# A change to a kernel

A Trainium2 kernel in raw Bass. Each change is traced through the code before it is run; then its result is given, and at the end why.

## The inputs

From the reference program:

~~~python
kernel_name = 'mk_vit_tower_cls_d1_tok_img1024_r4_28602a'
~~~

The reference program's inputs, by name, type and shape:

~~~text
x: float32 [8, 512, 256, 4]
cls_tok: float32 [1, 1, 256]
L0_tok_weight: float32 [256, 4]
L0_tok_weighted_sum: float32 [256, 256]
L0_attn_WQ: float32 [256, 256]
L0_attn_WK: float32 [256, 256]
L0_attn_WV: float32 [256, 256]
L0_attn_WO: float32 [256, 256]
L0_ffn_router_w: float32 [256, 8]
L0_ffn_router_b: float32 [8]
L0_ffn_w1: float32 [8, 256, 64]
L0_ffn_w2: float32 [8, 64, 1024]
L0_ffn_lin2_w: float32 [1024, 256]
L0_ffn_lin2_b: float32 [256]
~~~

## The kernel

This version passes the check below. Parts that the changes do not touch are left out, as marked.

~~~python
from contextlib import ExitStack
import concourse.bass as bass
from concourse import mybir
ALU = mybir.AluOpType
ACT = mybir.ActivationFunctionType
AX_X = mybir.AxisListType.X
F32 = mybir.dt.float32
BF16 = mybir.dt.bfloat16
P = 128
B, S, IN, DD = 8, 512, 256, 4
D, NH, DK = 256, 16, 16
NE, RK, F = 8, 64, 1024
NT = S // P
KX = IN * DD // P
HT = D // P
NC = NE * RK // P
NF = F // P
# ... lines 18 to 22 left out
STACK = DK * len(Q_PART)
MAX_UNITS = [(qt, h, n) for qt, n in ((0, 4), (1, 2), (2, 1), (3, 1)) for h in range(0, NH, n)]
EXP_UNITS = [[(j, 1) for j in range(4)], [(j, 1) for j in range(4)], [(0, 2), (2, 2)], [(0, 4)]]
N_EXP = 4 * sum(len(u) for u in EXP_UNITS)
S_CLS, S_MAX, S_MT, S_EXP = 0, 1, 1 + len(MAX_UNITS), 2 + len(MAX_UNITS)
S_USES = S_EXP + N_EXP
MAX_FROM = 1
SLOTS = 3
# ... lines 31 to 62 stand in the diff
BODY_USES = len(BODY_ORDER)
assert BODY_USES % SLOTS == 0 and S_USES % SLOTS == 0
OFFSET = {"pro": {u: n for n, u in enumerate(PRO_ORDER)},
          "body": {u: n + len(PRO_ORDER) for n, u in enumerate(BODY_ORDER)},
          "last": {u: n + len(PRO_ORDER) for n, u in enumerate(LAST_ORDER)},
# ... lines 68 to 72 left out
def first(b):
    return isinstance(b, int) and b == 0
# ... lines 75 to 83 left out
class Steps:
    def __init__(self, eng, sem):
        self.eng, self.sem, self.base, self.n = eng, sem, 0, 0
    def __call__(self, ins):
        self.n += 1
        ins.then_inc(self.sem, 1)
# ... lines 90 to 96 left out
def build(nc, x, cls_tok, weight, wsum, WQ, WK, WV, WO, rw, rb, w1, w2, lw, lb, out):
    ctx = ExitStack()
    with ctx:
        def sb(name, shape, dt=F32):
            return ctx.enter_context(nc.sbuf_tensor(name, shape, dt))
        def sem(name):
            return ctx.enter_context(nc.semaphore(name))
        bank = [ctx.enter_context(nc.psum_tensor(f"bank{i}", [P, 512], F32)) for i in range(8)]
        scratch = nc.dram_tensor("qk_parts", (3, 4 * P, S), BF16, kind="Internal").ap()
        ident = sb("ident", [P, P])
# ... lines 107 to 116 left out
        wtok = sb("wtok", [P, KX, D])
        wq = sb("wq", [P, HT, 2 * D])
        wv = sb("wv", [P, HT, D])
        wo = sb("wo", [P, HT, D])
        rw_sb = sb("rw_sb", [P, HT, NE])
        rb_sb = sb("rb_sb", [P, NE])
        w1_sb = sb("w1_sb", [P, HT, NE * RK])
# ... lines 124 to 130 left out
        xT = sb("xT", [P, 4, 4 * P])
        hn = sb("hn", [P, NT, D])
        hc = sb("hc", [P, NT, D])
        x1 = sb("x1", [P, NT, D])
        x1b = sb("x1b", [P, NT, D])
        z = sb("z", [P, NT, D])
        zT = sb("zT", [P, HT, S])
        aT = sb("aT", [P, HT, S])
        stats = sb("stats", [P, NT, 6])
# ... lines 140 to 143 left out
        parts = sb("parts", [P, 3, 4, S], BF16)
        qs = sb("qs", [P, NH, S], BF16)
        ks = sb("ks", [P, NH, S], BF16)
        va = sb("va", [P, NT, NH, 2 * DK])
# ... lines 148 to 151 left out
        mT = sb("mT", [P, S], BF16)
        pcls = sb("pcls", [P, NT, NH])
        ocls = sb("ocls", [P, NT, NH, DK + 1])
        pt = sb("pt", [P, 2, 4, S])
        ot = sb("ot", [P, 2, S])
# ... lines 157 to 162 stand in the diff
        cmp1 = sb("cmp1", [P, NT, NE, NE])
        cmp2 = sb("cmp2", [P, NT, NE, NE])
        rank = sb("rank", [P, NT, NE])
        mw = sb("mw", [P, NT, NE])
        tm = sb("tm", [P, 2, NE * RK])
        tT = sb("tT", [P, NC, S])
        g = sb("g", [P, 3, S])
# ... lines 170 to 173 left out
        rest = tm
# ... lines 175 to 187 left out
        z_ready = sem("z_ready")
        first_ready, second_ready, third_ready = sem("first_ready"), sem("second_ready"), sem("third_ready")
# ... lines 190 to 207 left out
        def written(eng, part, name, b):
            ps, full, free, k = d_at(part, name, b)
            eng.wait_ge(full, k + 1)
            return ps, free
        def taken(eng, part, name, b):
            ps, full, free, k = d_at(part, name, b)
            eng.wait_ge(free, k + 1)
        def scored(eng, n, b):
            ps, full, free, k = s_at(n, b)
            eng.wait_ge(full, k + 1)
            return ps, free
        def score_taken(eng, n, b):
            ps, full, free, k = s_at(n, b)
            eng.wait_ge(free, k + 1)
        block = ctx.enter_context(nc.Block())
        @block.sync
        def _(sp):
# ... lines 225 to 230 left out
            def stack(b):
                wait(sp, scr_r, 2 * len(Q_PART) * 16 * b)
                for p, ready in enumerate((first_ready, second_ready, third_ready)):
                    sp.wait_ge(ready, 4 * b + 4)
                    sp.dma_start(scratch[p].rearrange("(a r) t -> r a t", r=P), parts[:, p, :, :]).then_inc(scr_w, 16)
# ... lines 236 to 249 left out
            sp.dma_start(hc[:, 0, :], cls_tok[0].broadcast_to([P, D])).then_inc(cls_in, 16)
            load_x(0, 0)
            load_x(0, 1)
            sp.dma_start(wq[:, :, 0:D], WQ.rearrange("(k p) n -> p k n", p=P)).then_inc(attn_w, 16)
            sp.dma_start(wq[:, :, D:2 * D], WK.rearrange("(k p) n -> p k n", p=P)).then_inc(attn_w, 16)
            sp.dma_start(wv[:, :, :], WV.rearrange("(k p) n -> p k n", p=P)).then_inc(attn_w, 16)
            sp.dma_start(wo[:, :, :], WO.rearrange("(k p) n -> p k n", p=P)).then_inc(attn_w, 16)
            sp.dma_start(rw_sb[:, :, :], rw.rearrange("(k p) n -> p k n", p=P)).then_inc(ffn_in, 16)
            sp.dma_start(rb_sb[:, :], rb.rearrange("(a n) -> a n", a=1).broadcast_to([P, NE])).then_inc(ffn_in, 16)
            for k in range(HT):
                sp.dma_start(w1_sb[:, k, :].rearrange("p (e r) -> p e r", r=RK),
                             w1[:, k * P:(k + 1) * P, :].rearrange("e p r -> p e r")).then_inc(ffn_in, 16)
            sp.dma_start(bias[:, :], lb.rearrange("(a n) -> a n", a=1).broadcast_to([P, D])).then_inc(last_bias, 16)
# ... lines 263 to 287 left out
        def _(pool):
# ... lines 289 to 327 left out
            def third_parts(b, tiles):
                for j in tiles:
                    pool.wait_ge(second_ready, 4 * b + j + 1)
                    if j == 0:
                        wait(pool, scr_w, 48 * b)
                    G.tensor_tensor(parts[:, 2, j, :], rest[:, j % 2, :], parts[:, 1, j, :], ALU.subtract).then_inc(third_ready, 1)
            def cls_values(b):
                pool.wait_ge(pcls_ready, b + 1)
                if first(b):
                    pool.wait_ge(vcls_ready, 2)
                wait(pool, num_ready, 4 * b)
                G.tensor_tensor(ocls[:, :, :, :],
                                pcls[:, :, :].rearrange("p t (h a) -> p t h a", a=1).broadcast_to([P, NT, NH, DK + 1]),
# ... lines 341 to 347 stand in the diff
                G.tensor_tensor(x1b[:, 0:tiles, :], x1[:, 0:tiles, :],
                                bias[:, :].rearrange("p (a d) -> p a d", a=1).broadcast_to([P, tiles, D]),
                                ALU.add).then_inc(x1b_ready, 1)
            rsqrt(0, 1)
            rsqrt(1, NT)
# ... lines 353 to 370 left out
        def _(act):
            A = nc.scalar
            def copy(part, name, b, dst, src):
                ps, free = written(act, part, name, b)
                A.activation(dst, src(ps), ACT.Copy).then_inc(free, 1)
            def first_part(part, b, nb, i):
                if i == 0:
                    wait(act, scr_w, 48 * nb)
                ps, free = written(act, part, ("qk", i), b)
# ... lines 380 to 413 stand in the diff
                        wait(act, lin_full, b)
                    else:
                        act.wait_ge(g_used, (NF - 1) * b + f - 2)
                    ps, free = written(act, part, ("w2", f), b)
                    A.activation(g[:, f % 3, 0:n], ps[:, 0:n], ACT.Gelu).then_inc(free, 1)
            def exps(b, c):
# ... lines 420 to 423 left out
                    wait(act, pv_used, (CHUNKS - 4) * b + (NT - 1) * q + kt + 1)
                n = S - P * (c % NT)
                for u, j, w in units_of(c):
                    ps, free = scored(act, u, b)
                    A.activation(pt[:, c % 2, j:j + w, 0:n], ps[:, 0:w * n].rearrange("p (h n) -> p h n", h=w),
# ... lines 429 to 435 stand in the diff
                gelus(part, b, n)
                act.wait_ge(cs_ready, b + 1)
                wait(act, ocls_ready, b)
                A.activation(pcls[:, :, :], cs[:, :, :], ACT.Exp, scale=DK ** -0.5).then_inc(pcls_ready, 1)
                for c in range(CHUNKS):
                    exps(b, c)
                tail(part, b, b + 1, new, NT)
            for i in range(HT):
# ... lines 444 to 457 left out
        def _(dve):
            V = nc.vector
            step = Steps(dve, dve_step)
            def layer_norm(n, src, tiles, meanwhile=None):
                even, odd = stats[:, 0:tiles, 0:3], stats[:, 0:tiles, 3:6]
                mean, dif, var = mv[:, 0, 0:tiles], mv[:, 1, 0:tiles], mv[:, 2, 0:tiles]
                V.tensor_tensor(mean, even[:, :, 1], odd[:, :, 1], ALU.add)
                V.tensor_tensor(dif, even[:, :, 1], odd[:, :, 1], ALU.subtract)
                step(V.tensor_tensor(var, even[:, :, 2], odd[:, :, 2], ALU.add))
                V.tensor_scalar(mean, mean, 0.5, None, ALU.mult)
                V.tensor_scalar(var, var, 1.0 / D, EPS, ALU.mult, ALU.add)
                step(V.scalar_tensor_tensor(out=dif, in0=dif, scalar=0.25, in1=dif, op0=ALU.mult, op1=ALU.mult))
                V.tensor_tensor(veps[:, 0:tiles], var, dif, ALU.add).then_inc(var_ready, 1)
                if meanwhile:
                    meanwhile()
                dve.wait_ge(rstd_ready, n + 1)
                for t in range(tiles):
                    ins = V.tensor_scalar(z[:, t, :], src[:, t, :], mv[:, 0, t:t + 1], rstd[:, t:t + 1], ALU.subtract, ALU.mult)
                ins.then_inc(z_ready, 1)
            def copy(part, name, b, dst, src):
                ps, free = written(dve, part, name, b)
                V.tensor_copy(dst, src(ps)).then_inc(free, 1)
            def take_x(part, b, t, half):
                copy(part, ("xt", t, half), b, xT[:, 2 * (t % 2) + half, :], lambda ps: ps[:, :])
            def take_h(part, b, t):
                if part != "pro" and t == 0:
                    dve.wait_ge(hc_ready, b + 1)
                copy(part, ("tok", t), b, hn[:, t, :], lambda ps: ps[:, 0:D])
                taken(dve, part, ("tok", t), b)
                step(V.bn_stats(stats[:, t, :], hn[:, t, :]))
            def split(part, b, nb, j):
                dve.wait_ge(first_ready, 4 * nb + j + 1)
# ... lines 490 to 497 stand in the diff
            def normalise(part, b, q):
                if q == 0:
                    dve.wait_ge(ocls_ready, b + 1)
                ps, free = written(dve, part, ("bt", q), b)
                group = ps[:, :].rearrange("p (t h d) -> p t h d", t=NT, h=4)
                wait(dve, at_ready, 4 * b + q)
                V.tensor_tensor(num[:, :, :, :], group[:, :, :, 0:DK + 1], ocls[:, :, 4 * q:4 * q + 4, :], ALU.add).then_inc(free, 1)
                taken(dve, part, ("bt", q), b)
                V.reciprocal(rden[:, :, :], num[:, :, :, DK]).then_inc(num_ready, 1)
                dve.wait_ge(num_ready, 4 * b + q + 1)
                o = at[:, :, 4 * DK * q:4 * DK * (q + 1)].rearrange("p t (h d) -> p t h d", h=4)
                r = rden[:, :, :].rearrange("p t (h a) -> p t h a", a=1).broadcast_to([P, NT, 4, DK])
# ... lines 510 to 516 stand in the diff
                bias_lg = rb_sb[:, :].rearrange("p (a e) -> p a e", a=1).broadcast_to([P, tiles, NE])
                if first(j):
                    dve.wait_ge(ffn_in, 64)
                step(V.tensor_tensor(own_lg, logits, bias_lg, ALU.add))
                step(V.tensor_reduce(lmax[:, 0:tiles], own_lg, AX_X, ALU.max))
                V.tensor_tensor(own_lg, own_lg, over_experts(lmax), ALU.subtract).then_inc(free, 1)
                dve.wait_ge(lexp, j + 1)
                step(V.tensor_reduce(lsum[:, 0:tiles], own_lg, AX_X, ALU.add))
# ... lines 525 to 533 left out
                step(V.tensor_tensor(eq, eq, low, ALU.mult))
                step(V.tensor_tensor(gt, gt, eq, ALU.add))
                step(V.tensor_reduce(rank[:, 0:tiles, :], gt, AX_X, ALU.add))
                step(V.scalar_tensor_tensor(out=mw[:, 0:tiles, :], in0=rank[:, 0:tiles, :], scalar=2.0,
# ... lines 538 to 563 stand in the diff
                if new:
                    dve.wait_ge(third_ready, 4 * j + 4)
                router(part, b, j, tiles)
                for t in range(tiles):
                    if t >= 2:
                        written(dve, part, ("tt", t - 2), b)
                    ps, free = written(dve, part, ("w1", t), b)
                    V.tensor_tensor(tm[:, t % 2, :].rearrange("p (e r) -> p e r", r=RK), ps[:, :].rearrange("p (e r) -> p e r", r=RK),
                                    mw[:, t, :].rearrange("p (e a) -> p e a", a=1).broadcast_to([P, NE, RK]), ALU.mult).then_inc(free, 1)
            def finish(b, tiles):
                dve.wait_ge(lin_full, b + 1)
                dve.wait_ge(x1b_ready, b + 1)
                for t in range(tiles):
                    V.tensor_tensor(x1b[:, t, :], bank[3 + t // 2][:, D * (t % 2):D * (t % 2 + 1)], x1b[:, t, :], ALU.add).then_inc(out_ready, 1)
            def maxima(b):
                ps, free = scored(dve, S_CLS, b)
                wait(dve, pcls_ready, b)
                V.tensor_copy(cs[:, :, :], ps[:, 0:NT * NH].rearrange("p (t h) -> p t h", h=NH)).then_inc(free, 1)
                for i, (qt, h, w) in enumerate(MAX_UNITS):
                    n = P * (qt + 1)
                    ps, free = scored(dve, S_MAX + i, b)
                    V.tensor_reduce(top[:, qt, h:h + w], ps[:, 0:w * n].rearrange("p (h n) -> p h n", h=w), AX_X, ALU.max).then_inc(free, 1)
# ... lines 586 to 594 left out
            def max_rows(b):
                ps, free = scored(dve, S_MT, b)
                V.tensor_copy(mT[STACK:P, :], ps[STACK:P, :]).then_inc(free, 1)
                score_taken(dve, S_MT, b)
                for q in range(4):
                    V.tensor_copy(qs[STACK:P, 4 * q:4 * q + 4, :],
                                  mT[STACK:P, :].rearrange("p (a t) -> p a t", a=1).broadcast_to([P - STACK, 4, S])).then_inc(qs_max, 1)
            def turn(part, b, tiles, new=True):
                maxima(b)
                max_rows(b)
# ... lines 605 to 629 stand in the diff
            V.tensor_copy(ks[STACK:P, :, :], select[STACK:P, :].rearrange("p (h a) -> p h a", a=1).broadcast_to([P - STACK, NH, S])).then_inc(stack_set, 1)
            taken(dve, "pro", ("wrep",), 0)
            for k in range(KX):
                ps, free = written(dve, "pro", ("wtok", k), 0)
                V.tensor_tensor(wtok[:, k, :], ps[:, 0:D], wrep, ALU.mult).then_inc(free, 1)
            taken(dve, "pro", ("ck",), 0)
            for ht in range(HT):
                ins = V.tensor_scalar(kblk[:, ht, :], headmask[:, ht, :], kc[:, ht:ht + 1], None, ALU.mult)
            ins.then_inc(kblk_ready, 1)
            taken(dve, "pro", ("cv",), 0)
            V.tensor_copy(at[:, 0, :].rearrange("p (h d) -> p h d", d=DK), vcls[:, :, 0:DK]).then_inc(vcls_ready, 1)
            for t in range(NT):
                take_x("pro", 0, t, 0)
# ... lines 643 to 648 stand in the diff
            per = step.n - before
            with dve.Fori(1, B - 1) as b:
                step.loop(b - 1, per)
                turn("body", b, NT)
# ... lines 653 to 656 left out
        def _(pe):
            T = nc.tensor
            def d_bank(part, name, b):
                ps, full, free, k = d_at(part, name, b)
                wait(pe, free, k)
                return ps, full
            def s_bank(n, b):
                ps, full, free, k = s_at(n, b)
                wait(pe, free, k)
                return ps, full
            def transpose_tiles(part, name, b, src, tiles):
                for ht in range(HT):
                    ps, full = d_bank(part, (name, ht), b)
                    for t in range(tiles):
                        ins = T.transpose(ps[:, t * P:(t + 1) * P], src[:, t, ht * P:(ht + 1) * P], ident[:, :])
                    ins.then_inc(full, 1)
            def xt(part, b, t, half):
                nb = 0 if part == "pro" else b + 1
                if half == 0:
                    pe.wait_ge(x_full[t % 2], 32 * nb + 16 * (t // 2) + 16)
                ps, full = d_bank(part, ("xt", t, half), b)
# ... lines 678 to 699 stand in the diff
                pe.wait_ge(ot_ready, 4 * b + q + 1)
                ps, full = d_bank(part, ("bt", q), b)
                for t in range(NT):
                    ins = T.transpose(ps[:, t * P:(t + 1) * P], ot[:, q % 2, t * P:(t + 1) * P], ident[:, :])
                ins.then_inc(full, 1)
# ... lines 705 to 712 stand in the diff
                for c in range(NC):
# ... lines 714 to 770 stand in the diff
                        taken(pe, tail_of(b)[0], ("tt", t), tail_of(b)[1])
                    if first(b):
                        pe.wait_ge(ffn_w, 32)
                ps, full = d_bank(part, ("w2", f), b)
                for c in range(NC):
                    ins = T.matmul(ps[:, 0:n], w2_sb[:, c, f * P:(f + 1) * P], tT[:, c, 0:n], start=(c == 0), stop=(c == NC - 1),
                                   skip_group_check=True)
                    if c < NC - 1:
                        between()
                ins.then_inc(full, 1)
                between()
            def ffn_out(part, b, f, n, between=lambda: None):
                taken(pe, part, ("w2", f), b)
                if f == 0:
                    wait(pe, ot_ready, 4 * b)
                for t in range(n // P):
                    ins = T.matmul(bank[3 + t // 2][:, D * (t % 2):D * (t % 2 + 1)], g[:, f % 3, t * P:(t + 1) * P], lw_sb[:, f, :],
                                   start=(f == 0 and t % 2 == 0), stop=(f == NF - 1), skip_group_check=True)
                    if t < n // P - 1:
                        between()
                ins.then_inc(g_used if f < NF - 1 else lin_full, 1)
                between()
            def cls_scores(b):
                ps, full = s_bank(S_CLS, b)
                part, turn_ = brought_up(b)
# ... lines 796 to 806 stand in the diff
                ps, full = s_bank(S_MAX + i, b)
                if i == 0:
                    pe.wait_ge(scr_r, 2 * len(Q_PART) * 16 * (b + 1))
                for j in range(w):
                    T.matmul(ps[:, j * n:(j + 1) * n], qs[0:STACK, h0 + j, qt * P:(qt + 1) * P], ks[0:STACK, h0 + j, 0:n],
                             start=True, stop=False, skip_group_check=True)
                    ins = T.matmul(ps[:, (j + 1) * n - P:(j + 1) * n], identb[:, :], maskq[:, :],
                                   start=False, stop=True, skip_group_check=True)
                ins.then_inc(full, 1)
            def turn_maxima(b):
                pe.wait_ge(mhl_ready, b + 1)
                ps, full = s_bank(S_MT, b)
                for t in range(NT):
                    ins = T.matmul(ps[STACK:P, t * P:(t + 1) * P], mhl[:, t, :], identb[:, :], start=True, stop=True)
                ins.then_inc(full, 1)
            def exp_unit(b, c, u, j, w):
                kt, n = c % NT, S - P * (c % NT)
                ps, full = s_bank(u, b)
                for i in range(w):
# ... lines 826 to 828 left out
                    ins = T.matmul(ps[:, i * n:i * n + P], identb[:, :], maskk[:, :], start=False, stop=True, skip_group_check=True)
                ins.then_inc(full, 1)
            def values(b, c):
                q, kt = c // NT, c % NT
                n = S - P * kt
                for u, _, _ in units_of(c):
                    score_taken(pe, u, b)
                if kt == 0:
                    if q < 2:
                        pe.wait_ge(out_ready, 4 * b + 1)
                    else:
                        pe.wait_ge(ot_ready, 4 * b + q - 1)
                for j in range(4):
# ... lines 842 to 898 stand in the diff
                tail(part, b, new, NT)
            pe.wait_ge(consts, CONSTS)
            pe.wait_ge(identb_ready, 1)
            pe.wait_ge(tok_w, 32)
            for i in range(HT):
                ps, full = d_bank("pro", ("ws", i), 0)
                for a in range(HT):
                    ins = T.transpose(ps[:, a * P:(a + 1) * P], ws_sb[:, a, i * P:(i + 1) * P], ident[:, :])
                ins.then_inc(full, 1)
            ps, full = d_bank("pro", ("wt",), 0)
            for a in range(HT):
                ins = T.transpose(ps[0:DD, a * P:(a + 1) * P], w_sb[:, a, :], ident[:, :])
            ins.then_inc(full, 1)
            taken(pe, "pro", ("wt",), 0)
            ps, full = d_bank("pro", ("wrep",), 0)
            T.matmul(ps[:, 0:D], spread4[:, :], wT[:, :], start=True, stop=True).then_inc(full, 1)
            both("pro", "ws", 0)
            for k in range(KX):
                ps, full = d_bank("pro", ("wtok", k), 0)
                T.matmul(ps[:, 0:D], spread[:, k % 4, :], wsT[:, k // 4, :], start=True, stop=True).then_inc(full, 1)
            pe.wait_ge(z_ready, 1)
            transpose_tiles("pro", "czt", 0, z, 1)
# ... lines 921 to 923 left out
            for ht in range(HT):
                for k in range(HT):
                    ins = T.matmul(ps[:, ht * P:(ht + 1) * P], wq[:, k, D + ht * P:D + (ht + 1) * P], zT[:, k, 0:P],
                                   start=(k == 0), stop=(k == HT - 1))
            ins.then_inc(full, 1)
            project("pro", ("cv",), 0, lambda k: zT[:, k, 0:P], lambda k: wv[:, k, :], D)
            for i in range(KX):
                taken(pe, "pro", ("wtok", i), 0)
# ... lines 932 to 939 stand in the diff
            with pe.Fori(1, B - 1) as b:
                turn("body", b, S)
            turn("last", B - 1, S, False)
            for f in range(NF):
                ffn_mid("end", B, f, S)
                if f:
                    ffn_out("end", B, f - 1, S)
            ffn_out("end", B, NF - 1, S)
INPUTS = ["x", "cls_tok", "L0_tok_weight", "L0_tok_weighted_sum", "L0_attn_WQ", "L0_attn_WK", "L0_attn_WV", "L0_attn_WO",
          "L0_ffn_router_w", "L0_ffn_router_b", "L0_ffn_w1", "L0_ffn_w2", "L0_ffn_lin2_w", "L0_ffn_lin2_b"]
def kernel(**inputs):
# ... lines 951 to 955 left out
    for name in INPUTS:
# ... lines 957 to 960 left out
        args.append(nc.dram_tensor("in_" + name, a.shape, mybir.dt.from_np(a.dtype), kind="ExternalInput").ap())
    args.append(nc.dram_tensor("out_h", (B, S + 1, D), F32, kind="ExternalOutput").ap())
# ... lines 963 to 965 left out
~~~

## The check

Each version is built for the chip and then run in the instruction-level simulator with its race detector on. The run must end, and the outputs must be finite and agree with the reference within bounds. A version can fail by a data race, a semaphore race, a deadlock, NaN or inf, wrong values, a read of memory that it has not written, or a refusal by the build. The simulator fills memory that was never written with NaN and refuses most reads of bytes that still belong to an earlier tile. The race detector takes semaphore waits and drains, with what follows from them, as order. Queue order serves between TensorE's matmuls and transposes, except in the row-tile case below; on another engine it does not order a compute instruction's write after an earlier compute instruction's read, whatever the distance. It also counts as data races, when nothing orders them, two engines on one PSUM bank and 32-partition quadrant, reads included; two matmuls from different row tiles of one tiling mode into one bank and quadrant; and two Pool instructions in which different Q7 cores both read or both write the same 16 partitions, the cores being counted from each operand's start partition. A wait on an engine's compute instruction covers its earlier compute instructions. Most reads of SBUF or PSUM bytes last written under another tensor's name are refused, padding included.

## Change 1, to the kernel above

~~~diff
--- before.py
+++ after.py
@@ -31,32 +31,32 @@
 CONSTS = 20
 def tok_uses(t):
     return [("xt", t, 0), ("xt", t, 1), ("tok", t)]
+UP_USES = [("zt1", 0), ("zt1", 1), ("qk", 0)]
 def tail_uses(new, tiles):
     def filler(*uses):
         return list(uses) if new else []
-    out = filler(("zt1", 0), ("zt1", 1), ("qk", 0))
-    out += [("bt", 3)] if tiles == NT else []
-    out += filler(("qk", 1)) + [("att", 0), ("att", 1)] + filler(("qk", 2))
-    out += [("wo", t) for t in range(tiles)]
-    out += filler(("qk", 3), ("v", 0), ("v", 1)) + [("zt2", 0), ("zt2", 1)] + filler(("v", 2)) + [("rt",)]
+    out = filler(("qk", 1)) + ([("bt", 3)] if tiles == NT else [])
+    out += filler(("qk", 2)) + [("att", 0), ("att", 1)] + filler(("qk", 3))
+    out += [("wo", t) for t in range(0, tiles, 2)]
+    out += filler(("v", 0)) + [("zt2", 0), ("zt2", 1)] + filler(("v", 2)) + [("lt",)]
     if tiles < NT:
-        return out + [("w1", 0), ("tt", 0)] + filler(("v", 3))
-    return out + [("w1", 0), ("w1", 1), ("w1", 2), ("tt", 0), ("w1", 3), ("tt", 1), ("tt", 2)] + filler(("v", 3)) + [("tt", 3)]
+        return out + [("w1", 0), ("rt",), ("tt", 0)]
+    return out + [("w1", 0), ("rt",), ("w1", 1), ("w1", 2), ("tt", 0), ("w1", 3), ("tt", 1), ("tt", 2), ("tt", 3)]
 def attention_uses(new):
-    out = [("xt", 0, 0), ("xt", 0, 1)] if new else []
+    out = tok_uses(0) + tok_uses(1)[0:2] if new else []
     for q in range(4):
-        if new:
-            out.append(("tok", q))
+        if new and q + 1 < NT:
+            out.append(("tok", q + 1))
         if q:
             out.append(("bt", q - 1))
-        if new and q + 1 < NT:
-            out += [("xt", q + 1, 0), ("xt", q + 1, 1)]
-    return out
+        if new and q + 2 < NT:
+            out += tok_uses(q + 2)[0:2]
+    return out + (UP_USES if new else [])
 W2_USES = [("w2", f) for f in range(NF)]
 PRO_ORDER = (
     [("ws", 0), ("ws", 1), ("wt",), ("wrep",)] + [("wtok", k) for k in range(KX)]
     + [("czt", 0), ("czt", 1), ("ck",), ("cv",)]
-    + [u for t in range(NT) for u in tok_uses(t)] + tail_uses(True, 1)
+    + [u for t in range(NT) for u in tok_uses(t)] + UP_USES + tail_uses(True, 1)
 )
 BODY_ORDER = W2_USES + attention_uses(True) + tail_uses(True, NT)
 LAST_ORDER = W2_USES + attention_uses(False) + tail_uses(False, NT)
@@ -157,6 +157,7 @@
         num = sb("num", [P, NT, 4, DK + 1])
         rden = sb("rden", [P, NT, 4])
         at = sb("at", [P, NT, D])
+        lgT = sb("lgT", [P, S])
         lg = sb("lg", [P, NT, NE])
         lmax = sb("lmax", [P, NT])
         lsum = sb("lsum", [P, NT])
@@ -341,7 +342,7 @@
                                 vcls[:, :, :].rearrange("p (a h) d -> p a h d", a=1).broadcast_to([P, NT, NH, DK + 1]),
                                 ALU.mult).then_inc(ocls_ready, 1)
             def add_bias(part, b, j, tiles):
-                taken(pool, part, ("wo", tiles - 1), b)
+                taken(pool, part, ("wo", 2 * ((tiles - 1) // 2)), b)
                 wait(pool, out_stored, 16 * j)
                 if first(j):
                     pool.wait_ge(last_bias, 16)
@@ -380,34 +381,36 @@
                 if i < HT:
                     A.activation(qT[:, i, :], ps[:, :], ACT.Copy)
                 A.activation(parts[:, 0, i, :], ps[:, :], ACT.Copy).then_inc(first_ready, 1)
-            def v_tile(part, b, t):
-                copy(part, ("v", t), b, va[:, t, :, 0:DK], lambda ps: ps[:, 0:D].rearrange("p (h d) -> p h d", d=DK))
+            def second_part(part, b, i):
+                taken(act, part, ("qk", i), b)
+                A.activation(parts[:, 1, i, :], rest[:, i % 2, :], ACT.Copy).then_inc(second_ready, 1)
+            def v_tiles(part, b, t):
+                copy(part, ("v", t), b, va[:, t:t + 2, :, 0:DK], lambda ps: ps[:, :].rearrange("p (t h d) -> p t h d", t=2, d=DK))
             def tT_tile(part, b, t):
                 copy(part, ("tt", t), b, tT[:, :, t * P:(t + 1) * P], lambda ps: ps[:, :].rearrange("p (c n) -> p c n", c=NC))
             def tail(part, b, nb, new, tiles):
                 if new:
-                    copy(part, ("zt1", 0), b, zT[:, 0, :], lambda ps: ps[:, :])
                     first_part(part, b, nb, 0)
                     first_part(part, b, nb, 1)
+                    second_part(part, b, 0)
+                    first_part(part, b, nb, 2)
+                    second_part(part, b, 1)
                 copy(part, ("att", 0), b, aT[:, 0, 0:tiles * P], lambda ps: ps[:, 0:tiles * P])
                 if new:
-                    first_part(part, b, nb, 2)
+                    second_part(part, b, 2)
                     first_part(part, b, nb, 3)
                     if part == "pro":
                         act.wait_ge(va_set, 1)
-                    v_tile(part, b, 0)
-                    v_tile(part, b, 1)
+                    v_tiles(part, b, 0)
                 copy(part, ("zt2", 0), b, aT[:, 0, 0:tiles * P], lambda ps: ps[:, 0:tiles * P])
                 if new:
-                    v_tile(part, b, 2)
+                    second_part(part, b, 3)
+                    v_tiles(part, b, 2)
+                copy(part, ("lt",), b, lgT[0:NE, 0:tiles * P], lambda ps: ps[0:NE, 0:tiles * P])
                 taken(act, part, ("rt",), b)
                 A.activation(lg[:, 0:tiles, :], lg[:, 0:tiles, :], ACT.Exp).then_inc(lexp, 1)
-                for t in range(min(tiles, NT - 1)):
+                for t in range(tiles):
                     tT_tile(part, b, t)
-                if new:
-                    v_tile(part, b, 3)
-                if tiles == NT:
-                    tT_tile(part, b, NT - 1)
             def gelus(part, b, n):
                 for f in range(NF):
                     if f < 3:
@@ -429,7 +432,7 @@
                                  ACT.Exp, scale=DK ** -0.5).then_inc(free, 1)
             def copy_h(b):
                 part, turn_ = tail_of(b)
-                taken(act, part, ("wo", 0 if first(b) else NT - 1), turn_)
+                taken(act, part, ("wo", 0 if first(b) else NT - 2), turn_)
                 A.activation(hc[:, :, :], hn[:, :, :], ACT.Copy).then_inc(hc_ready, 1)
             def turn(part, b, n, new=True):
                 copy_h(b)
@@ -490,8 +493,9 @@
                 wait(dve, third_ready, 4 * nb + j - 1)
                 ps, free = written(dve, part, ("qk", j), b)
                 V.tensor_tensor(rest[:, j % 2, :], ps[:, :], parts[:, 0, j, :], ALU.subtract).then_inc(free, 1)
-                taken(dve, part, ("qk", j), b)
-                V.tensor_copy(parts[:, 1, j, :], rest[:, j % 2, :]).then_inc(second_ready, 1)
+            def take_z(part, b):
+                copy(part, ("zt1", 0), b, zT[:, 0, :], lambda ps: ps[:, :])
+                copy(part, ("zt1", 1), b, zT[:, 1, :], lambda ps: ps[:, :])
             def take_group(b, q):
                 dve.wait_ge(pv_full, 4 * b + q + 1)
                 V.tensor_copy(ot[:, q % 2, :], bank[3 + q % 2][:, :]).then_inc(ot_ready, 1)
@@ -510,7 +514,7 @@
                 V.tensor_tensor(o, num[:, :, :, 0:DK], r, ALU.mult).then_inc(at_ready, 1)
             def router(part, b, j, tiles):
                 ps, free = written(dve, part, ("rt",), b)
-                logits = ps[:, 0:tiles * NE].rearrange("p (t e) -> p t e", e=NE)
+                logits = ps[:, 0:tiles * P].rearrange("p (t e) -> p t e", e=P)[:, :, 0:NE]
                 own_lg = lg[:, 0:tiles, :]
                 def over_experts(a):
                     return a[:, 0:tiles].rearrange("p (t a) -> p t a", a=1).broadcast_to([P, tiles, NE])
@@ -538,26 +542,28 @@
                                             in1=own_lg, op0=ALU.is_lt, op1=ALU.mult))
             def tail(part, b, j, new, tiles):
                 if new:
-                    copy(part, ("zt1", 1), b, zT[:, 1, :], lambda ps: ps[:, :])
+                    split(part, b, j, 0)
                 if tiles == NT:
                     take_group(b, 3)
                 if new:
-                    split(part, b, j, 0)
+                    split(part, b, j, 1)
                 if tiles == NT:
                     normalise(part, b, 3)
-                if new:
-                    split(part, b, j, 1)
                 copy(part, ("att", 1), b, aT[:, 1, 0:tiles * P], lambda ps: ps[:, 0:tiles * P])
                 if new:
                     split(part, b, j, 2)
-                for t in range(tiles):
+                for t in range(0, tiles, 2):
+                    w = min(2, tiles)
                     if part != "pro" and t == 0:
                         dve.wait_ge(hc_ready, b + 1)
                         dve.wait_ge(x1b_ready, b + 1)
                     ps, free = written(dve, part, ("wo", t), b)
-                    V.tensor_tensor(x1[:, t, :], ps[:, 0:D], hc[:, t, :], ALU.add).then_inc(free, 1)
+                    V.tensor_tensor(x1[:, t:t + w, :], ps[:, 0:w * D].rearrange("p (t d) -> p t d", t=w), hc[:, t:t + w, :],
+                                    ALU.add).then_inc(free, 1)
                     taken(dve, part, ("wo", t), b)
-                    step(V.bn_stats(stats[:, t, :], x1[:, t, :]))
+                    for i in range(t, t + w):
+                        ins = V.bn_stats(stats[:, i, :], x1[:, i, :])
+                    step(ins)
                 n = {"pro": 2, "last": 2 * B + 1}[part] if part != "body" else 2 * b + 4
                 layer_norm(n, x1, tiles, (lambda: split(part, b, j, 3)) if new else None)
                 copy(part, ("zt2", 1), b, aT[:, 1, 0:tiles * P], lambda ps: ps[:, 0:tiles * P])
@@ -605,25 +611,31 @@
                 if new:
                     take_x(part, b, 0, 0)
                     take_x(part, b, 0, 1)
+                    take_h(part, b, 0)
+                    take_x(part, b, 1, 0)
+                    take_x(part, b, 1, 1)
                 finish(b, tiles)
                 for q in range(4):
                     if q:
                         take_group(b, q - 1)
-                    if new:
-                        take_h(part, b, q)
+                    if new and q + 1 < NT:
+                        take_h(part, b, q + 1)
+                    if new and q + 2 == NT:
+                        layer_norm(2 * b + 3, hn, NT)
                     if q:
                         normalise(part, b, q - 1)
-                    if new and q + 1 < NT:
-                        take_x(part, b, q + 1, 0)
-                        take_x(part, b, q + 1, 1)
-                if new:
-                    layer_norm(2 * b + 3, hn, NT)
+                    if new and q + 2 < NT:
+                        take_x(part, b, q + 2, 0)
+                        take_x(part, b, q + 2, 1)
+                if new:
+                    take_z(part, b)
                 tail(part, b, b + 1, new, NT)
             dve.wait_ge(consts, CONSTS)
             V.tensor_copy(identb[:, :], ident[:, :]).then_inc(identb_ready, 1)
             dve.wait_ge(cls_in, 16)
             step(V.bn_stats(stats[:, 0, :], hc[:, 0, :]))
             layer_norm(0, hc, 1)
+            V.memset(lgT[:, :], 0.0)
             V.memset(va[:, :, :, DK:DK + 1], 1.0)
             V.memset(va[:, :, :, DK + 1:2 * DK], 0.0).then_inc(va_set, 1)
             V.memset(vcls[:, :, DK:DK + 1], 1.0).then_inc(vcls_ready, 1)
@@ -643,6 +655,7 @@
                 take_x("pro", 0, t, 1)
                 take_h("pro", 0, t)
             layer_norm(1, hn, NT)
+            take_z("pro", 0)
             tail("pro", 0, 0, True, 1)
             before = step.n
             turn("body", 0, 1)
@@ -678,22 +691,36 @@
                 for k in range(4):
                     ins = T.transpose(ps[:, k * P:(k + 1) * P], xin[:, t % 2, (4 * half + k) * P:(4 * half + k + 1) * P], ident[:, :])
                 ins.then_inc(full, 1)
-            def tok(part, b, t, half):
-                taken(pe, part, ("xt", t, half), b)
-                if half == 0:
+            def tok(part, b, t, quarter):
+                if quarter % 2 == 0:
+                    taken(pe, part, ("xt", t, quarter // 2), b)
+                if quarter == 0:
                     ps, full = d_bank(part, ("tok", t), b)
                 else:
                     ps, full, _, _ = d_at(part, ("tok", t), b)
-                for k in range(4):
-                    ins = T.matmul(ps[:, 0:D], xT[:, 2 * (t % 2) + half, k * P:(k + 1) * P], wtok[:, 4 * half + k, :],
-                                   start=(half == 0 and k == 0), stop=(half == 1 and k == 3), skip_group_check=True)
-                if half == 1:
+                for k in (2 * quarter, 2 * quarter + 1):
+                    ins = T.matmul(ps[:, 0:D], xT[:, 2 * (t % 2) + k // 4, (k % 4) * P:(k % 4 + 1) * P], wtok[:, k, :],
+                                   start=(k == 0), stop=(k == KX - 1), skip_group_check=True)
+                if quarter == 3:
                     ins.then_inc(full, 1)
             def project(part, name, b, lhs, rhs, width):
                 ps, full = d_bank(part, name, b)
                 for k in range(HT):
                     ins = T.matmul(ps[:, 0:width], lhs(k), rhs(k), start=(k == 0), stop=(k == HT - 1))
                 ins.then_inc(full, 1)
+            def bring_up(part, b):
+                def zt1(ht):
+                    ps, full = d_bank(part, ("zt1", ht), b)
+                    for t in range(NT):
+                        ins = T.transpose(ps[:, t * P:(t + 1) * P], z[:, t, ht * P:(ht + 1) * P], ident[:, :])
+                    ins.then_inc(full, 1)
+                def qk0():
+                    both(part, "zt1", b)
+                    qk_tile(part, b, 0)
+                def after_norm():
+                    pe.wait_ge(z_ready, 2 if part == "pro" else 2 * b + 4)
+                    zt1(0)
+                return [after_norm, lambda: zt1(1), qk0]
             def qk_tile(part, b, j):
                 project(part, ("qk", j), b, lambda k: wq[:, k, j * P:(j + 1) * P], lambda k: zT[:, k, :], S)
             def back(part, b, q):
@@ -705,8 +732,15 @@
             def both(part, name, b):
                 taken(pe, part, (name, 0), b)
                 taken(pe, part, (name, 1), b)
-            def v_tile(part, b, t):
-                project(part, ("v", t), b, lambda k: zT[:, k, t * P:(t + 1) * P], lambda k: wv[:, k, :], D)
+            def pair(part, name, b, t0, tiles, src, w):
+                ps, full = d_bank(part, (name, t0), b)
+                for t in range(t0, min(t0 + 2, tiles)):
+                    for k in range(HT):
+                        ins = T.matmul(ps[:, D * (t - t0):D * (t - t0 + 1)], src[:, k, t * P:(t + 1) * P], w[:, k, :],
+                                       start=(k == 0), stop=(k == HT - 1))
+                ins.then_inc(full, 1)
+            def w1_tile(part, b, t):
+                project(part, ("w1", t), b, lambda k: aT[:, k, t * P:(t + 1) * P], lambda k: w1_sb[:, k, :], NE * RK)
             def weighted(part, b, t):
                 taken(pe, part, ("w1", t), b)
                 ps, full = d_bank(part, ("tt", t), b)
@@ -714,57 +748,51 @@
                     ins = T.transpose(ps[:, c * P:(c + 1) * P], tm[:, t % 2, c * P:(c + 1) * P], ident[:, :])
                 ins.then_inc(full, 1)
             def tail(part, b, new, tiles):
-                if new:
-                    pe.wait_ge(z_ready, 2 if part == "pro" else 2 * b + 4)
-                    transpose_tiles(part, "zt1", b, z, NT)
                 if tiles == NT:
                     values(b, CHUNKS - 1)
                 if new:
-                    both(part, "zt1", b)
-                    qk_tile(part, b, 0)
+                    qk_tile(part, b, 1)
                 if tiles == NT:
                     back(part, b, 3)
                 if new:
-                    qk_tile(part, b, 1)
+                    qk_tile(part, b, 2)
                 if tiles == NT:
                     pe.wait_ge(at_ready, 4 * b + 4)
                 else:
                     pe.wait_ge(vcls_ready, 2)
                 transpose_tiles(part, "att", b, at, tiles)
                 if new:
-                    qk_tile(part, b, 2)
+                    qk_tile(part, b, 3)
                 both(part, "att", b)
-                for t in range(tiles):
-                    project(part, ("wo", t), b, lambda k: aT[:, k, t * P:(t + 1) * P], lambda k: wo[:, k, :], D)
-                if new:
-                    qk_tile(part, b, 3)
-                    v_tile(part, b, 0)
-                    v_tile(part, b, 1)
+                for t in range(0, tiles, 2):
+                    pair(part, "wo", b, t, tiles, aT, wo)
+                if new:
+                    pair(part, "v", b, 0, NT, zT, wv)
                 pe.wait_ge(z_ready, 2 * b + 5 if part == "body" else {"pro": 3, "last": 2 * B + 2}[part])
                 transpose_tiles(part, "zt2", b, z, tiles)
                 if new:
-                    v_tile(part, b, 2)
+                    pair(part, "v", b, 2, NT, zT, wv)
                 both(part, "zt2", b)
                 if part == "pro":
                     pe.wait_ge(ffn_in, 64)
+                ps, full = d_bank(part, ("lt",), b)
+                for k in range(HT):
+                    ins = T.matmul(ps[0:NE, 0:tiles * P], rw_sb[:, k, :], aT[:, k, 0:tiles * P], start=(k == 0), stop=(k == HT - 1))
+                ins.then_inc(full, 1)
+                w1_tile(part, b, 0)
+                taken(pe, part, ("lt",), b)
                 ps, full = d_bank(part, ("rt",), b)
                 for t in range(tiles):
-                    o = ps[:, t * NE:(t + 1) * NE]
-                    for k in range(HT):
-                        ins = T.matmul(o, aT[:, k, t * P:(t + 1) * P], rw_sb[:, k, :], start=(k == 0), stop=(k == HT - 1))
-                ins.then_inc(full, 1)
-                for t in range(min(tiles, NT - 1)):
-                    project(part, ("w1", t), b, lambda k: aT[:, k, t * P:(t + 1) * P], lambda k: w1_sb[:, k, :], NE * RK)
+                    ins = T.transpose(ps[:, t * P:(t + 1) * P], lgT[:, t * P:(t + 1) * P], ident[:, :])
+                ins.then_inc(full, 1)
+                if tiles == NT:
+                    w1_tile(part, b, 1)
+                    w1_tile(part, b, 2)
                 weighted(part, b, 0)
                 if tiles == NT:
-                    t = NT - 1
-                    project(part, ("w1", t), b, lambda k: aT[:, k, t * P:(t + 1) * P], lambda k: w1_sb[:, k, :], NE * RK)
-                    weighted(part, b, 1)
-                    weighted(part, b, 2)
-                if new:
-                    v_tile(part, b, 3)
-                if tiles == NT:
-                    weighted(part, b, 3)
+                    w1_tile(part, b, 3)
+                    for t in range(1, NT):
+                        weighted(part, b, t)
             def ffn_mid(part, b, f, n, between=lambda: None):
                 if f == 0:
                     for t in range(n // P):
@@ -796,11 +824,13 @@
                 taken(pe, part, ("qk", 1), turn_)
                 if first(b):
                     pe.wait_ge(kblk_ready, 1)
-                for qt in range(NT):
+                def tile(qt):
                     for ht in range(HT):
                         ins = T.matmul(ps[:, qt * NH:(qt + 1) * NH], qT[:, ht, qt * P:(qt + 1) * P], kblk[:, ht, :],
-                                       start=(ht == 0), stop=(ht == HT - 1))
-                ins.then_inc(full, 1)
+                                       start=(ht == 0), stop=(ht == HT - 1), skip_group_check=True)
+                    if qt == NT - 1:
+                        ins.then_inc(full, 1)
+                return iter([lambda qt=qt: tile(qt) for qt in range(NT)])
             def max_unit(b, i):
                 qt, h0, w = MAX_UNITS[i]
                 n = P * (qt + 1)
@@ -842,57 +872,52 @@
                     ins = T.matmul(bank[3 + q % 2][32 * j:32 * j + 32, P * kt:S], va[:, kt, 4 * q + j, :], pt[:, c % 2, j, 0:n],
                                    start=(kt == 0), stop=(kt == NT - 1), skip_group_check=True)
                 ins.then_inc(pv_full if kt == NT - 1 else pv_used, 1)
+            def nothing():
+                pass
             def attend_group(part, b, q, new):
                 c = NT * q
                 pe.wait_ge(qs_max, 4 * b + q + 1)
                 units = [[lambda c=c, u=u: exp_unit(b, c, *u) for u in units_of(c)] for c in range(c, c + NT)]
-                units[0][0]()
-                units[0][1]()
-                if q:
-                    values(b, c - 1)
-                if new:
-                    tok(part, b, q, 0)
-                units[0][2]()
-                if new:
-                    tok(part, b, q, 1)
-                units[0][3]()
-                units[1][0]()
-                values(b, c)
-                units[1][1]()
-                if q:
-                    back(part, b, q - 1)
-                units[1][2]()
-                if new and q + 1 < NT:
-                    xt(part, b, q + 1, 0)
-                units[1][3]()
-                units[2][0]()
-                values(b, c + 1)
-                if new and q + 1 < NT:
-                    xt(part, b, q + 1, 1)
-                units[2][1]()
-                units[3][0]()
-                values(b, c + 2)
+                tok_step = [lambda i=i: tok(part, b, q + 1, i) for i in range(4)] if new and q + 1 < NT else [nothing] * 4
+                back_step = (lambda: back(part, b, q - 1)) if q else nothing
+                before = (lambda: values(b, c - 1)) if q else nothing
+                x_step = [lambda i=i: xt(part, b, q + 2, i) for i in range(2)] if new and q + 2 < NT else [nothing] * 2
+                up = bring_up(part, b) if new and q + 1 == NT else [nothing] * 3
+                for item in (
+                        units[0][0], tok_step[0], units[0][1], before, units[0][2], tok_step[1], units[0][3], tok_step[2],
+                        units[1][0], lambda: values(b, c), units[1][1], tok_step[3], units[1][2], back_step, up[0],
+                        units[1][3], x_step[0], up[1], units[2][0], lambda: values(b, c + 1), units[2][1], x_step[1], up[2],
+                        units[3][0], lambda: values(b, c + 2)):
+                    item()
             def turn(part, b, n, new=True):
                 units = iter(range(len(MAX_UNITS)))
+                cls_tiles = cls_scores(b)
                 def one_unit():
                     for i in units:
                         max_unit(b, i)
                         break
+                def one_cls_tile():
+                    for tile in cls_tiles:
+                        tile()
+                        break
                 for f in range(NF - 1):
-                    between = one_unit if f >= MAX_FROM else lambda: None
-                    if f == MAX_FROM:
-                        cls_scores(b)
+                    between = one_unit if f >= MAX_FROM else one_cls_tile
                     ffn_mid(part, b, f, n, between)
                     if f:
                         ffn_out(part, b, f - 1, n, between)
                 for i in units:
                     max_unit(b, i)
                 ffn_mid(part, b, NF - 1, n)
-                ffn_out(part, b, NF - 2, n)
-                turn_maxima(b)
                 if new:
                     xt(part, b, 0, 0)
                     xt(part, b, 0, 1)
+                turn_maxima(b)
+                ffn_out(part, b, NF - 2, n)
+                if new:
+                    for i in range(4):
+                        tok(part, b, 0, i)
+                    xt(part, b, 1, 0)
+                    xt(part, b, 1, 1)
                 ffn_out(part, b, NF - 1, n)
                 for q in range(4):
                     attend_group(part, b, q, new)
@@ -932,8 +957,10 @@
             for t in range(NT):
                 for half in range(2):
                     xt("pro", 0, t, half)
-                for half in range(2):
-                    tok("pro", 0, t, half)
+                for i in range(4):
+                    tok("pro", 0, t, i)
+                for stage in bring_up("pro", 0):
+                    stage()
             tail("pro", 0, True, 1)
             pe.wait_ge(stack_set, 1)
             turn("body", 0, P)
~~~

### Trace

1. The hunks, in order.
 - Use lists: `UP_USES` is new. `qk` moves within `tail_uses`, `wo` and `v` become pairs, and `lt` is added before `rt`. `attention_uses` runs one x tile further ahead.
 - `lgT` [P, S] is added in SBUF. `add_bias` waits on `("wo", 2 * ((tiles - 1) // 2))`.
 - ACT: `second_part` takes over the write of `parts[:, 1]`, `v_tiles` writes pairs, and an `lt` copy goes to `lgT`. The `zt1` 0 copy leaves ACT.
 - DVE: `take_z` is new. The router reads transposed logits, `wo` is added in pairs, `turn` and `tail` are reordered, and `lgT` is cleared.
 - PE: `tok` goes by quarters. `bring_up`, `pair`, `w1_tile` and a two-step router are new, cls tiles are spread over f = 0, and the attention items become a list. The prologue calls `bring_up`.

2. Use counts. BODY has W2 8, attention 5 + 3 + 4 + 2 + 1 = 15, UP 3 and tail 22. That is 48, and 48 % 3 = 0, so the assert holds. PRO is 16 + 12 + 3 + 14 = 45.

3. Does PE open banks in the body's listed order? After `ffn_mid` 7 come xt00, xt01, tok0, xt10, xt11. Then q=0 gives tok1, xt20, xt21; q=1 gives tok2, bt0, xt30, xt31; q=2 gives tok3, bt1; q=3 gives bt2, zt1 0, zt1 1, qk0. This equals `attention_uses(True)`. The tail runs qk1, bt3, qk2, att, qk3, wo0, wo2, v0, zt2, v2, lt, w1 0, rt, w1 1, w1 2, tt0, w1 3, tt1 to tt3, also as listed.

4. Who writes `lgT` before the transposes read all 128 partitions? `V.memset(lgT[:, :], 0.0)` precedes the DVE memset that carries `va_set`, and ACT does `act.wait_ge(va_set, 1)` before its first `lt` copy. PE waits `taken(pe, part, ("lt",), b)` before transposing. No unwritten byte is read.

5. `second_part` reads `rest[:, i % 2, :]` on ACT. The RAW is closed by `taken(act, part, ("qk", i), b)`, since the split's subtract increments `free`. Can split j overwrite it early? Split j waits `third_ready` at 4·nb + j − 1, so third part j−2 is done. That part waited `second_ready`, so ACT's read of j−2 is done too.

6. `pair` writes two 256-column halves, 512 fp32 in all, which is one bank. The second half's start clears the bank's written bits but no data, as the Trainium skill's PSUM page states, and the first half is already complete. The values stay right.

7. cls tiles: `ffn_mid` at f=0 calls `between` three times inside the loop and once at its end, so all four tiles run and the fourth carries `full`. `max_unit` begins at f=1, after them.

8. Body slots around the moved work. tok0 needs xt00 and xt01 taken by DVE, which come after `max_rows`. `turn_maxima` is issued before tok0, so DVE can reach them. xt10 and xt11 reuse the banks of xt00 and xt01, which are free by then. `finish` waits `lin_full`, and `ffn_out` 7 follows xt11. The x loads on the sync queue are in left-out lines, so their order there is not judged.

9. Body bring-up: at q=3 PE waits `z_ready` at 2·b + 4. For b=0 that is 4. The prologue gives 3, and `layer_norm(2 * b + 3, hn, NT)` runs in DVE's q=2 trip, needing tok3, which PE issued in its own q=2. It is reachable there.

10. The prologue call. The new lines are
 `for i in range(4):` / `tok("pro", 0, t, i)` / `for stage in bring_up("pro", 0):` / `stage()`.
 Both inner `for` lines stand at the same indent, four deeper than `for t in range(NT):`, while `tail("pro", 0, True, 1)` is back at the outer indent. The stages therefore run inside the tile loop, once per t, and not once after it.

11. What does the first trip need? At t=0 PE issues xt(0,0), xt(0,1) and the four quarters of tok 0, then `after_norm`: `pe.wait_ge(z_ready, 2 if part == "pro" else 2 * b + 4)`, which waits for 2. `z_ready` is incremented once per `layer_norm`, by `ins.then_inc(z_ready, 1)`. `layer_norm(0, hc, 1)` gives 1. The second increment comes from `layer_norm(1, hn, NT)`.

12. Can DVE reach that second increment? Its prologue loop is `for t in range(NT):` with `take_x("pro", 0, t, 0)`, `take_x("pro", 0, t, 1)` and `take_h("pro", 0, t)`. `layer_norm(1, hn, NT)` stands after the loop, because it normalises four tiles. At t=1, `take_x` does `written(dve, "pro", ("xt", 1, 0), 0)`, waiting for a transpose that PE issues only in its t=1 trip. PE is held at `z_ready` 2 in its t=0 trip.

13. Does anything else raise `z_ready`? In the printed lines only `layer_norm` does, and every later call on DVE follows this one. The bring-up's wait is on PE's own in-order stream, so no later xt can pass it. The cycle is closed: PE waits on DVE's `z_ready`, and DVE waits on PE's xt(1, 0). It holds on every schedule.

14. Even past that wait, trip t=0 would already open ("zt1", 0) out of order in PRO_ORDER. That is secondary, since it is never reached.

15. Weighing: the body order, the slots, `lgT` and `rest` close by their lines. The prologue's nested bring-up stops PE in its first tile trip, before any output is produced, and no race or value fault precedes it. The forecast is a hang.

Verdict before the run: it deadlocks (chance of passing: 3 in 100).

### Result

The version deadlocked.

~~~text
DeadlockException: Deadlock detected!
simulate(): machine quiescent with 25 timeline(s) still parked — deadlock:
  core 0 I-1107: parked on SemWait { wait: SyncWait { sync_type: semaphore, id: 107, ant_name: Some("d_full1"), wait_mode: sem_ge_imm, wait_value: Some(7), wait_reg: None }, receive_overhead_ns: 7 }
  core 0 I-2250: parked on SemWait { wait: SyncWait { sync_type: semaphore, id: 130, ant_name: Some("z_ready"), wait_mode: sem_ge_imm, wait_value: Some(2), wait_reg: None }, receive_overhead_ns: 12 }
  core 0 I-278: parked on SemWait { wait: SyncWait { sync_type: semaphore, id: 128, ant_name: Some("var_ready"), wait_mode: sem_ge_imm, wait_value: Some(2), wait_reg: None }, receive_overhead_ns: 35 }
[cut]
~~~

## Trying a fix

Steps 10 to 13 found this fault. `z_ready` at 2 is PE's wait in the tile loop; `d_full1` at 7 is likely DVE's for ("xt", 1, 0), use 19 over three slots; `var_ready` at 2 is likely Pool's. The message is cut. Bring-up must follow all four tiles.

~~~diff
--- before.py
+++ after.py
@@ -960,6 +960,6 @@
                 for i in range(4):
                     tok("pro", 0, t, i)
-                for stage in bring_up("pro", 0):
-                    stage()
+            for stage in bring_up("pro", 0):
+                stage()
             tail("pro", 0, True, 1)
             pe.wait_ge(stack_set, 1)
~~~

After the patch PE issues xt and tok for all four tiles, so DVE reaches `layer_norm(1, hn, NT)` and raises `z_ready` to 2. The three stages then open their banks once, in `PRO_ORDER`. The remaining risk is in left-out Pool and sync orders: `second_part(part, b, 3)` now follows the zt2 copy, so Pool must run its rsqrt before the third part of tile 3. Since the change edits neither order, a pass is likely. Chance of passing: 88 in 100.

The patched version passed the check.

The run confirms that the dedent removes the deadlock, on the simulator only; the patched version was not run on a chip. It cures the fault: the three stages run once, after all four tiles. The rest of the change stays. That the waits on `d_full1` and `var_ready` are DVE's and Pool's is an inference from the counts, since the lines of `d_at` and of Pool's `rsqrt` are left out; the wait on `z_ready` at 2 does not rest on it. The pass also bears out the forecast on Pool's order.

## Why change 1 failed

The deciding rule comes from the code: a wait whose only increment depends on later instructions of the waiting queue never ends. Before the change, PE's prologue loop held only xt and tok work. The wait for `z_ready` at 2 stood in `tail`, after that loop, so DVE had all four tiles before PE stopped for the norm.

A chip would hang too, since the Trainium skill's page "Debugging Trainium Hangs" lists unsatisfiable semaphore waits as a cause; not run there.

The trace in hindsight. Steps 10 to 13 decided it and hold. The recounts agree: 48 body uses, 45 prologue uses, four cls tiles at f = 0, `z_ready` 3 after the prologue. Step 8 left the x loads unjudged because their lines are left out; the patched version's pass settles in the simulator that the body order runs. The second matter, in step 14, opening ("zt1", 0) out of order, is absent from the patched version, where `bring_up` runs once after the loop.

To carry over. When a stage that waits on a whole-loop result is moved, check its indent against the producer's loop: a wait inside the loop deadlocks when the other engine can raise the awaited count only after work that the waiting engine issues later, here in its own later trips.
